# A change to a kernel

A Trainium2 kernel in raw Bass. Each change is traced through the code before it is run; then its result is given, and at the end why.

## The inputs

The reference program's inputs, by name, type and shape:

~~~text
L0_attn_x: float32 [16, 256, 128]
L0_attn_h_filter: float32 [4, 128]
L0_attn_g_filter: float32 [4, 128]
L0_attn_h_synth: float32 [4, 128]
L0_attn_g_synth: float32 [4, 128]
L0_attn_norm_gamma: float32 [128]
L0_attn_norm_beta: float32 [128]
L0_ffn_ln1_w: float32 [4, 128]
L0_ffn_ln2_w: float32 [4, 128]
L0_ffn_wq: float32 [4, 128, 1024]
L0_ffn_wk: float32 [4, 128, 256]
L0_ffn_wv: float32 [4, 128, 256]
L0_ffn_wo: float32 [4, 1024, 128]
L0_ffn_wr: float32 [4, 128, 8]
L0_ffn_wg: float32 [4, 8, 128, 256]
L0_ffn_wu: float32 [4, 8, 128, 256]
L0_ffn_wd: float32 [4, 8, 256, 128]
L0_c: float32 [16, 128]
L0_wmod: float32 [128, 768]
~~~

## The kernel

This version passes the check below. Parts that the changes do not touch are left out, as marked.

~~~python
from contextlib import ExitStack
import numpy as np
import concourse.bass as bass
from concourse import mybir
F32 = mybir.dt.float32
F32R = mybir.dt.float32r
BF16 = mybir.dt.bfloat16
U32 = mybir.dt.uint32
ALU = mybir.AluOpType
ACT = mybir.ActivationFunctionType
AX = mybir.AxisListType.X
P = 128
B, S, C = 16, 256, 128
NT = B * S // P
ST = S // P
L, NH, NKV, HD, FF, NE = 4, 16, 4, 64, 256, 8
TAPS = 4
LH = 8
EPS = 1e-5
ATTN_EPS = 1e-6
NEG = -8.0e9
SCALE = HD ** -0.5
NIT = L * B
HB = 8
NB = NIT // HB
CAP = HB * S
PT = 20
HS = 2 * PT + 2
FULL_AFTER = 6
FULL_TILES = (2 * S * FULL_AFTER - NE * (P - 1)) // P
# ... lines 31 to 36 stand in the diff
K_ID, K_MASK, K_BD, K_IOTA, K_COS, K_SIN, K_TRI, K_BASE, K_FULL, K_UPTO, K_TILE, K_END = (
    0, 128, 384, 512, 520, 776, 1032, 1160, 1168, 1184, 1248, 1249)
def shape_constants():
    pos = np.arange(S, dtype=np.float32)
    inv = (1.0 / np.float32(10000.0) ** (np.arange(0, HD, 2, dtype=np.float32) / np.float32(HD))).astype(np.float32)
# ... lines 42 to 74 left out
    def take(self, *shape):
        n = int(np.prod(shape))
        ap = self.t[:, self.at:self.at + n]
        self.at += n
        assert self.at <= self.size, self.at
        if len(shape) == 2:
            ap = ap.rearrange("p (a b) -> p a b", a=shape[0])
        if len(shape) == 3:
            ap = ap.rearrange("p (a b c) -> p a b c", a=shape[0], b=shape[1])
        if len(shape) == 4:
            ap = ap.rearrange("p (a b c d) -> p a b c d", a=shape[0], b=shape[1], c=shape[2])
        return ap
def half_step_places():
    at = {}
    even, dense = (0, 1, 2, 3, 5, 6), range(8)
    for b in range(NB):
        if b == 0:
            plan = ((1, dense), (2, dense), (3, dense), (4, dense), (5, even), (6, (0, 1, 2, 3)))
        elif b < NB - 1:
# ... lines 94 to 96 left out
        places = [(HB * (b + 1) + u, p) for u, ps in plan for p in ps]
# ... lines 98 to 100 left out
        assert len(places) == HS or b == NB - 1
# ... lines 102 to 106 left out
def number_slots(half_steps, placed):
    s, t, u = {}, {}, {}
    def moe(b, hs, gates):
        m = hs // 2
        g = b * PT + m
        if hs % 2 == 0:
            if m < PT:
                u["rows", g] = len(u)
            if m > 0:
                u["gated", g - 1] = len(u)
        else:
            if m < PT:
# ... lines 119 to 123 left out
        if (it, p) in half_steps:
            moe(*half_steps[it, p], u)
    def scores(it, q):
        for i in range(4):
            s["head", it, q, i] = len(s)
# ... lines 129 to 135 left out
    for it in range(-1, NIT + 1):
        now, coming, old = 0 <= it < NIT, it + 1 < NIT, it >= 1
# ... lines 138 to 152 left out
        if coming:
# ... lines 154 to 157 left out
        if coming:
# ... lines 159 to 163 left out
        if coming:
# ... lines 165 to 174 left out
        if coming:
# ... lines 176 to 181 left out
    for hs in range(placed, HS):
        moe(NB - 1, hs, s)
    return s, t, u
def bass_program(nc, I, out):
    ctx = ExitStack()
    with ctx:
        ARENA_AT, SIZE = 20480, 52200
        arena = Arena(nc.alloc_sbuf_tensor_at("arena", [P, SIZE], F32, offset=ARENA_AT), SIZE)
# ... lines 190 to 196 left out
        rows_out = [nc.dram_tensor(f"rows_out{h}", (ROWS, C), F32, kind="Internal").ap() for h in range(2)]
# ... lines 198 to 207 left out
        psum = ctx.enter_context(nc.psum_tensor("psum", [P, 8, 512], F32))
        sems = {}
        def sem(name):
            if name not in sems:
                sems[name] = ctx.enter_context(nc.semaphore(name))
            return sems[name]
# ... lines 214 to 232 left out
        arena.at = at_wq
# ... lines 234 to 236 left out
        arena.at = shared
# ... lines 238 to 253 left out
        share = arena.take(2, NT)
# ... lines 255 to 281 left out
        is_now = arena.take(NE)
        tile_done = arena.take(1)
        dead_at_end = arena.at
        to_turn = arena.take(N_QK, 512)
        turned_part = arena.take(N_QK, 512)
# ... lines 287 to 293 stand in the diff
        probsT = arena.take(8, 3 * P)
        oT = arena.take(NH // 2, S)
        h_hi = take_tensor("h_hi", S)
        h_lo = take_tensor("h_lo", S)
        w_raw = arena.take(3 * FF)
# ... lines 299 to 301 left out
        X_RING, W_RING, Y_RING = 3, 2, 3
        x_rows = arena.take(X_RING, 2, C)
        y_rows = arena.take(Y_RING, 2, C)
# ... lines 305 to 323 left out
        arena.at = at_routed
# ... lines 325 to 332 left out
        arena.at = norm_end
# ... lines 334 to 337 left out
        rows = arena.take(5, C)
# ... lines 339 to 346 left out
        arena.at = at_xc
# ... lines 348 to 358 left out
        arena.at = dead_at_end
        x1_last = arena.take(NT, C)
        LAST_RING = 4
        back_last = arena.take(LAST_RING, ST, 2, C)
        assert arena.at <= dead_at_end + 2 * N_QK * 512 + 2 * (2 + NH // 2) * S
        def zero_piece(rows, q):
            n = ZERO_ROWS * C
            return rows.rearrange("(p r) c -> p (r c)", p=P)[:, q * n:(q + 1) * n]
# ... lines 367 to 377 left out
        half_steps, placed = half_step_places()
        S_AT, T_AT, U_AT = number_slots(half_steps, placed)
# ... lines 380 to 390 left out
        def u_is_full(eng, key):
            eng.wait_ge(sem("u_full"), U_AT[key] + 1)
        def s_was_read(eng, key):
            eng.wait_ge(sem("s_free"), S_AT[key] + 1)
# ... lines 395 to 397 left out
            eng.wait_ge(sem("u_free"), U_AT[key] + 1)
        def y_stored(eng, pairs):
            for k in range(Y_RING):
                at_least(eng, f"y_rows_out{k}", 32 * ((pairs - k + Y_RING - 1) // Y_RING))
        LAST_LOOP_PAIR = (NB - 1) * PT + placed // 2
# ... lines 403 to 408 stand in the diff
        def gate_banks(g):
            first = min(gate_bank(g, 0), gate_bank(g, 1))
            return slice(first, first + 2)
        def gate_is_full(eng, g):
            if drains(g):
                s_is_full(eng, ("gate", g, 1))
            else:
                u_is_full(eng, ("gate", g, 1))
# ... lines 417 to 433 left out
        def _(sp):
# ... lines 435 to 456 left out
            def zero(rows):
                for q in range(ZERO_PIECES):
                    sp.dma_start(zero_piece(rows, q), zeros).then_inc(sem("rows_zeroed"), 16)
# ... lines 460 to 474 left out
            load(norm_kept, rows[0:B, 0:4, :].rearrange("p k c -> p (k c)"), "norm_stored")
            load(gb_kept, rows[0:B, 4, :], "norm_stored")
# ... lines 477 to 480 left out
            for a in rows_out:
# ... lines 482 to 504 left out
                        c = k * QK_COLS + (s - NE) * QK_PIECE
                        load(wqk_kept[l + 1][:, c:c + QK_PIECE], w[:, 0:QK_PIECE], "w_stored")
            def load_wqk(l):
                s_is_full(sp, ("qk", l * B - 1, N_QK - 1))
                sp.wait_ge(sem("w_stored"), pieces_stored(l * (NE + 2)))
                for k, w in enumerate((wqk_hi.bitcast(F32), wqk_lo.bitcast(F32))):
# ... lines 511 to 518 stand in the diff
                elif m < others_from(b):
                    table, i = more_tiles, 2 * (m - FULL_PT) + j
                else:
                    table, i = other_tiles, 2 * (m - others_from(b)) + j
                sp.load([row_reg[j], expert_reg[j]], table[i:i + 1, 0:2])
            def tile_rows(j):
# ... lines 525 to 527 left out
            def fetch(b, m):
                g = b * PT + m
                if m == 0:
                    sp.wait_ge(sem("full_tiles_ready"), b + 1)
                    for k in range(2):
                        sp.wait_ge(sem(f"rows_sent{k}"), 64 * (HB * b + FULL_AFTER) // 2)
                    sp.wait_ge(sem("w_stored"), pieces_stored(b // 2 * (NE + 2) + NE))
                if b == NB - 1 and m == FULL_PT:
                    sp.wait_ge(sem("more_tiles_ready"), 1)
                    for k in range(2):
                        sp.wait_ge(sem(f"rows_sent{k}"), 64 * (HB // 2 * b + (MORE_AFTER + 1 - k) // 2))
                if m == others_from(b):
                    sp.wait_ge(sem("other_tiles_ready"), b + 1)
                    for k in range(2):
                        sp.wait_ge(sem(f"rows_sent{k}"), 64 * (HB // 2) * (b + 1))
                if g >= X_RING:
                    u_is_full(sp, ("rows", g - X_RING))
# ... lines 545 to 552 left out
            def fetch_down(b, m):
                g = b * PT + m
# ... lines 555 to 560 left out
            def put_back(b, m):
                g = b * PT + m
                if m == 0 and b >= 2:
                    sp.wait_ge(sem("rows_back"), 64 * HB * (b - 1))
                for j in range(2):
# ... lines 566 to 568 left out
                    sp.dma_start(rows_out[b % 2][tile_rows(j), :], y_rows[:, g % Y_RING, j, :]) \
                        .then_inc(sem(f"y_rows_out{g % Y_RING}"), 16)
            def tile_set(b, k):
                late = b == NB - 1 and k == others_from(b)
                if k < PT and not late:
                    fetch(b, k)
                if 1 <= k <= PT:
# ... lines 576 to 583 left out
            def turn_halves(it, units):
                s_was_read(sp, ("qk", it, units[-1]))
# ... lines 586 to 595 left out
            for it in range(NIT):
# ... lines 597 to 611 left out
                for p in range(8):
# ... lines 613 to 616 left out
                    if p == 3 and it % HB == HB - 1 and it > HB:
                        begin(it // HB)
                    if p == 3 and it + 1 < NIT:
# ... lines 620 to 622 left out
                    if p == 6 and it == HB:
                        begin(0)
                    if p == 6 and it + 1 < NIT:
                        turn_halves(it + 1, range(N_QK1, N_QK))
            s_is_full(sp, ("head", NIT - 1, 3, 3))
# ... lines 628 to 632 left out
            for k in range((half_steps[NIT, 0][1] + 4) // 2, PT + 3):
                tile_set(NB - 1, k)
# ... lines 635 to 641 left out
        def _(pe):
# ... lines 643 to 728 left out
            def weigh(it, q, i):
# ... lines 730 to 732 left out
                def head(h, tile):
# ... lines 734 to 814 left out
            def turn_rows(g):
                pe.wait_ge(sem(f"x_rows_in{g % X_RING}"), 32 * (g // X_RING + 1))
                u_is_free(("rows", g))
                for j in range(2):
                    mm = T.transpose(psum[:, u_bank(("rows", g)), j * P:(j + 1) * P], x_rows[:, g % X_RING, j, :], ident)
                mm.then_inc(sem("u_full"), 1)
            def gate_and_up(g):
                pe.wait_ge(sem(f"gu_in{g % W_RING}"), 32 * (g // W_RING + 1))
                u_was_read(pe, ("rows", g))
                for j in range(2):
                    key = ("gate", g, j)
                    if drains(g):
                        at_least(pe, "s_free", S_AT[key] - S_RING + 1)
# ... lines 828 to 835 left out
            def turn_gated(g):
                if drains(g):
                    s_was_read(pe, ("gate", g, 1))
# ... lines 839 to 861 left out
            def moe(b, hs):
                m = hs // 2
                g = b * PT + m
                if hs % 2 == 0:
                    if m < PT:
# ... lines 867 to 869 left out
                else:
                    if m < PT:
# ... lines 872 to 877 left out
            for it in range(-1, NIT + 1):
                now, coming, old = 0 <= it < NIT, it + 1 < NIT, it >= 1
# ... lines 880 to 894 left out
                if coming:
# ... lines 896 to 899 left out
                if coming:
# ... lines 901 to 905 left out
                if coming:
# ... lines 907 to 916 left out
                if coming:
# ... lines 918 to 923 left out
            for hs in range(placed, HS):
                moe(NB - 1, hs)
        @block.scalar
        def _(act):
            A = nc.scalar
            act.wait_ge(sem("pool_const"), 2)
            for name in ACT_FROM_ONE:
                A.copy(done_flags[:, 0:1], done_flags[:, 5:6]).then_inc(sem(name), 1)
                act.wait_ge(sem(name), 1)
            act.wait_ge(sem("c_in"), 16)
            A.activation(scT, cT, ACT.Silu).then_inc(sem("silu_c"), 1)
            for q in range(4):
                act.wait_ge(sem("centred"), q + 1)
                A.activation(sq[:, tiles_of(q), :], xc_a[:, tiles_of(q), :], ACT.Square).then_inc(sem("squared"), 1)
            act.wait_ge(sem("hp_zeroed"), 1)
            act.wait_ge(sem("mod_copied"), 1)
            for b in range(B):
                act.wait_ge(sem("xcT_mm"), b + 1)
                A.activation(hp[b // LATE][:, b % LATE, 1:S + 1], psum[:, 2 + b % 4, 0:S], ACT.Identity,
                             bias=modcol[:, 0, b:b + 1], scale=modcol[:, 1, b:b + 1]).then_inc(sem("hp_ready"), 1)
            act.wait_ge(sem("wqk_raw_in"), 16)
            act.wait_ge(sem("small_in"), 32)
            A.copy(wqk_hi, wqk).then_inc(sem("wqk_hi_ready"), 1)
            act.wait_ge(sem("qmin_ready"), 2)
            A.activation(rden, rden, ACT.Exp).then_inc(sem("qexp_ready"), 1)
            act.wait_ge(sem("v_tok_mm"), 1)
            for h in range(2):
                A.copy(v_tok[:, 4 * h:4 * h + 4, :].rearrange("p a b -> p (a b)"), psum[:, 4 + h, :]) \
                    .then_inc(sem("v_tok_ready"), 1)
            act.wait_ge(sem("numden_mm"), 2)
            A.copy(second_num.rearrange("p b n -> p (b n)"), psum[:, 3, :])
            A.copy(second_den.rearrange("p b n -> p (b n)"), psum[:, 5, :]).then_inc(sem("second_copied"), 1)
            for b in range(LATE):
                act.wait_ge(sem("yt_mm"), b + 1)
                A.copy(x[:, ST * b:ST * b + ST, :].rearrange("p a b -> p (a b)"),
                       psum[:, [0, 1, 6, 7][b % 4], 0:S]).then_inc(sem("yt_copied"), 1)
            def copy_late(k):
                t_is_full(act, ("late", k))
                s = LATE + 2 * k
# ... lines 963 to 973 stand in the diff
                for i in range(4):
                    key = ("probs", it, q, i)
                    t_is_full(act, key)
                    A.copy(probsT[:, 4 * (q % 2) + i, :], psum[:, t_bank(key), 0:3 * P]).then_inc(sem("t_free"), 1)
            def copy_v(it):
                t_is_full(act, ("v", it))
                A.copy(v.rearrange("p t c -> p (t c)"), psum[:, t_bank(("v", it)), :]).then_inc(sem("t_free"), 1)
            def copy_h(it):
                t_is_full(act, ("h", it))
                ln = lnw[:, 0, it // B:it // B + 1]
                A.mul(h_hi, psum[:, t_bank(("h", it)), 0:S], ln)
                A.mul(hT, psum[:, t_bank(("h", it)), 0:S], ln).then_inc(sem("t_free"), 1)
            def squares(it, k, mean_of, name):
                for t in range(ST):
                    ins = A.activation(junk[:, k, t, :], x[:, it % B * ST + t, :], ACT.Square, scale=C ** -0.5,
                                       accum_out=mean_of[:, t:t + 1])
                ins.then_inc(sem(name), 1)
            def square_rows(it):
                if it < B:
                    act.wait_ge(sem("x_started"), it + 1)
                if it >= B:
                    act.wait_ge(sem("x_ready"), it - B + 1)
                squares(it, 0, ms, "ms_ready")
            def scale_rows(it):
                act.wait_ge(sem("rstd_ready"), it + 1)
                for t in range(ST):
                    ins = A.mul(z[:, t, :], x[:, it % B * ST + t, :], rstd[:, t:t + 1])
                ins.then_inc(sem("z_ready"), 1)
# ... lines 1002 to 1004 left out
            def scale_routed(it):
                act.wait_ge(sem("rstd2_ready"), it + 1)
                at_least(act, f"rows_sent{it % 2}", 64 * (it // 2))
                for t in range(ST):
                    ins = A.mul(z2[:, it % 2, t, :], x[:, it % B * ST + t, :], rstd2[:, t:t + 1])
                ins.then_inc(sem("z2_ready"), 1)
            def copy_routed(it):
                t_is_full(act, ("routed", it))
                A.mul(h2T, psum[:, t_bank(("routed", it)), 0:S], lnw[:, 1, it // B:it // B + 1]).then_inc(sem("t_free"), 1)
            def copy_logits(it):
                t_is_full(act, ("logits", it))
                A.copy(logits.rearrange("p t e -> p (t e)"), psum[:, t_bank(("logits", it)), 0:ST * NE]) \
                    .then_inc(sem("t_free"), 1)
            def copy_ranks(it):
                t_is_full(act, ("ranks", it))
                A.copy(ranks.rearrange("p t e -> p (t e)"), psum[:, t_bank(("ranks", it)), 0:(ST + 1) * NE]) \
                    .then_inc(sem("t_free"), 1)
            def share_out(it):
                act.wait_ge(sem("gap_ready"), it + 1)
                A.activation(half_tanh, gap, ACT.Tanh, scale=0.5).then_inc(sem("tanh_ready"), 1)
            def round_piece(it):
                if it in PIECES:
# ... lines 1027 to 1030 left out
                    A.copy(w_hi[:, cols], w_raw[:, cols]).then_inc(sem("w_hi_ready"), 1)
            def round_rows(g):
                u_is_full(act, ("rows", g))
                l = g // PT // 2
                A.mul(xT_hi, psum[:, u_bank(("rows", g)), 0:2 * P], lnw[:, 1, l:l + 1]).then_inc(sem("xT_hi_ready"), 1)
            def open_gate(g):
                gate_is_full(act, g)
                A.activation(th, psum[:, gate_banks(g), 0:FF], ACT.Tanh, scale=0.5).then_inc(sem("th_ready"), 1)
            def round_gated(g):
                u_is_full(act, ("gated", g))
                A.copy(hh_hi, psum[:, u_bank(("gated", g)), :]).then_inc(sem("hh_hi_ready"), 1)
            def copy_y(g):
                t_is_full(act, ("y", g))
                at_least(act, f"y_rows_out{g % Y_RING}", 32 * (g // Y_RING))
                A.mul(y_rows[:, g % Y_RING, :, :].rearrange("p t c -> p (t c)"), psum[:, t_bank(("y", g)), 0:2 * P], 0.5) \
                    .then_inc(sem("t_free"), 1)
            def moe(b, hs):
                m = hs // 2
                g = b * PT + m
                if hs % 2 == 0:
                    if m < PT:
# ... lines 1052 to 1054 left out
                else:
                    if m < PT:
                        open_gate(g)
            def moe_end(b, hs):
                if hs % 2 == 1 and hs > 1:
                    copy_y(b * PT + hs // 2 - 1)
# ... lines 1061 to 1066 left out
            for it in range(-1, NIT + 1):
                now, coming, old = 0 <= it < NIT, it + 1 < NIT, it >= 1
# ... lines 1069 to 1078 left out
                if coming:
# ... lines 1080 to 1083 left out
                if coming:
# ... lines 1085 to 1089 left out
                if coming:
# ... lines 1091 to 1127 left out
            for hs in range(placed, HS):
                moe(NB - 1, hs)
                moe_end(NB - 1, hs)
        @block.gpsimd
        def _(pool):
            G = nc.gpsimd
            G.memset(minus_half, -0.5).then_inc(sem("pool_const"), 1)
            G.memset(done_flags[:, 5:8], 0.0).then_inc(sem("pool_const"), 1)
            pool.wait_ge(sem("pool_const"), 2)
            for name in POOL_FROM_ONE:
                G.memset(done_flags[:, 1:2], 0.0).then_inc(sem(name), 1)
                pool.wait_ge(sem(name), 1)
            for h in range(2):
                for a, n in ((hp, S), (low1, S // 2), (high1, S // 2), (low2, S // 4), (high2, S // 4)):
                    G.memset(a[h][:, :, 0:1], 0.0)
                    ins = G.memset(a[h][:, :, n + 1:a[h].shape[-1]], 0.0)
            ins.then_inc(sem("hp_zeroed"), 1)
            G.memset(zeros, 0.0).then_inc(sem("zeros_ready"), 1)
            pool.wait_ge(sem("zeros_ready"), 1)
            for q in range(4):
                pool.wait_ge(sem("var_ready"), q + 1)
                G.tensor_tensor(rstd0[:, tiles_of(q)], var[:, tiles_of(q)], minus_half, ALU.pow) \
                    .then_inc(sem("rstd0_ready"), 1)
            def norm_root(s, k):
                pool.wait_ge(sem("norm_var"), 2 * s + k + 1)
                G.tensor_tensor(norm_rstd[:, k, :], norm_var[:, k, :], minus_half[:, 0:ST], ALU.pow) \
# ... lines 1154 to 1157 left out
            def gather(it):
                if it % HB == 0:
                    last = (it // HB - 1) * PT
                    for k in range(Y_RING):
                        pool.wait_ge(sem(f"y_rows_out{k}"), 32 * ((last - k + Y_RING - 1) // Y_RING))
                if it > B:
                    pool.wait_ge(sem("x_ready"), it - B)
                for t in range(ST):
                    for j in range(2):
                        G.indirect_dma_start(back[:, t, j, :], None, rows_out[it // HB % 2],
                                             bass.IndirectOffsetOnAxis(place_of[:, it % B * ST + t, j:j + 1], 0)) \
                            .then_inc(sem("rows_back"), 16)
            def root(it):
                pool.wait_ge(sem("ms_ready"), it + 1)
                G.tensor_scalar(ms, ms, EPS, None, ALU.add).then_inc(sem("ms_safe"), 1)
                pool.wait_ge(sem("ms_safe"), it + 1)
                G.tensor_tensor(rstd, ms, minus_half[:, 0:ST], ALU.pow).then_inc(sem("rstd_ready"), 1)
            def root_routed(it):
                pool.wait_ge(sem("ms2_ready"), it + 1)
                G.tensor_scalar(ms2, ms2, EPS, None, ALU.add).then_inc(sem("ms2_safe"), 1)
                pool.wait_ge(sem("ms2_safe"), it + 1)
                G.tensor_tensor(rstd2, ms2, minus_half[:, 0:ST], ALU.pow).then_inc(sem("rstd2_ready"), 1)
            def scatter(it):
# ... lines 1181 to 1183 left out
                b = it // HB
                if it % HB == 0 and b >= 2:
                    u_is_full(pool, ("rows", (b - 1) * PT - 1))
                for t in range(ST):
                    for j in range(2):
                        G.indirect_dma_start(rows_in[b % 2],
                                             bass.IndirectOffsetOnAxis(place_of[:, it % B * ST + t, j:j + 1], 0),
                                             z2[:, it % 2, t, :], None).then_inc(sem(f"rows_sent{it % 2}"), 16)
            def normalise(it, q):
                pool.wait_ge(sem("rinv_ready"), 4 * it + q + 1)
                r = rinv[:, q, :].rearrange("p (i t) -> p i t", t=2)
                for t in range(2):
                    a = probs[:, q, :, 0:P] if t == 0 else probs[:, q, :, P:3 * P]
                    ins = G.tensor_tensor(a, a, r[:, :, t:t + 1].broadcast_to([P, 4, P * (t + 1)]), ALU.mult)
                ins.then_inc(sem("probs_ready"), 1)
            def low_piece(it):
                if it in PIECES:
                    pool.wait_ge(sem("w_hi_ready"), PIECES.index(it) + 1)
                    cols = slice(0, 3 * FF if is_expert(it) else QK_PIECE)
                    G.tensor_tensor(w_lo[:, cols], w_raw[:, cols], w_hi[:, cols].bitcast(F32), ALU.subtract) \
                        .then_inc(sem("w_lo_ready"), 1)
            def rope_adds(it, units):
                pool.wait_ge(sem(f"turned_in{units[0]}"), 32 * (it + 1))
                for u in units:
                    G.tensor_tensor(keys_and_queries(it, u), keys_and_queries(it, u), turned_part[:, u, :], ALU.add) \
                        .then_inc(sem("rope_done"), 1)
            for it in range(-1, NIT + 1):
                now, coming, old = 0 <= it < NIT, it + 1 < NIT, it >= 1
# ... lines 1212 to 1215 left out
                if it >= 2:
                    scatter(it - 2)
                if coming:
                    root(it + 1)
                if now and it + 3 < B:
# ... lines 1221 to 1227 stand in the diff
                if now:
                    normalise(it, 1)
                    low_piece(it)
                if coming:
                    rope_adds(it + 1, range(N_QK1))
                if it == -1:
                    norm_root(it + 3, 0)
                if now:
                    normalise(it, 2)
                if B <= it + 2 < NIT and (it + 2) % HB == 0:
                    gather(it + 2)
# ... lines 1239 to 1256 stand in the diff
            class Steps:
                def __init__(self, name, base):
                    self.name, self.base, self.n = name, base, 0
                def __call__(self, ins):
                    ins.then_inc(sem(self.name), 1)
# ... lines 1262 to 1271 left out
            def centre(q):
# ... lines 1273 to 1275 left out
                step(V.tensor_scalar(mean[:, t], mean[:, t], 1.0 / C, None, ALU.mult))
                V.tensor_tensor(xc_a[:, t, :], x_in[:, t, :], per_row(mean[:, t]), ALU.subtract) \
                    .then_inc(sem("centred"), 1)
            def variance(q):
# ... lines 1280 to 1282 left out
                V.tensor_scalar(var[:, t], var[:, t], 1.0 / C, EPS, ALU.mult, ALU.add).then_inc(sem("var_ready"), 1)
            def divide(q):
                t = tiles_of(q)
                dve.wait_ge(sem("rstd0_ready"), q + 1)
                V.tensor_tensor(xc_a[:, t, :], xc_a[:, t, :], per_row(rstd0[:, t]), ALU.mult) \
# ... lines 1288 to 1293 left out
            def norm_rows():
                dve.wait_ge(sem("rows_in"), 32)
                rt = rtmp[0:B]
                rw = rows[0:B]
                for src, dst in ((0, rt[:, 2, :]), (3, rw[:, 4, :])):
                    g = psum[0:B, 1, src * C:(src + 1) * C]
                    step(V.tensor_copy(rt[:, 3, :], g))
                    step(V.scalar_tensor_tensor(rt[:, 0, :], rt[:, 3, :], -1.0, rt[:, 3, :], ALU.mult, ALU.max))
                    step(V.tensor_scalar(rt[:, 0, :], rt[:, 0, :], 0.25, None, ALU.max))
                    step(V.tensor_scalar(rt[:, 1, :], rt[:, 3, :], 0.0, 2.0, ALU.is_ge, ALU.mult))
                    step(V.scalar_tensor_tensor(dst, rt[:, 1, :], -1.0, rt[:, 0, :], ALU.add, ALU.mult))
                step(V.tensor_tensor(rw[:, 0, :], rt[:, 2, :], gamma_beta[0:B, 0, :], ALU.mult))
                step(V.tensor_tensor(rw[:, 1, :], rt[:, 2, :], gamma_beta[0:B, 1, :], ALU.mult))
# ... lines 1307 to 1331 left out
            def analyse(src, dst, f, n):
                for k in range(TAPS):
                    a = src[:, :, k:k + 2 * n - 1:2]
                    tap = filt[:, f, k:k + 1]
                    if k == 0:
                        step(V.tensor_scalar(dst, a, tap, None, ALU.mult))
                    else:
                        step(V.scalar_tensor_tensor(dst, a, tap, dst, ALU.mult, ALU.add))
# ... lines 1340 to 1360 left out
            for g in range(4):
                zs = zsum[:, 4 * g:4 * g + 4].rearrange("p (b a) -> p b a", a=1).broadcast_to([P, 4, P])
                step(V.tensor_tensor(zmat[:, 4 * g:4 * g + 4, :], bd4, zs, ALU.mult))
            analyse(hp[1], inner(high1[1], S // 2), 1, S // 2)
            dve.wait_ge(sem("q_tok_mm"), 1)
            for h in range(2):
                ins = V.tensor_copy(q_tok[:, 4 * h:4 * h + 4, :].rearrange("p a b -> p (a b)"), psum[:, 2 + h, :])
            ins.then_inc(sem("q_tok_ready"), 1)
            analyse(low1[0], inner(high2[0], D), 1, D)
            dve.wait_ge(sem("kv_mm"), 1)
            for g in range(4):
                bank, odd, b0 = [6, 7, 0, 1][g], g // 2, 8 * (g % 2)
                ins = V.tensor_tensor(kvm[:, b0 + odd:b0 + odd + 7:2, :],
                                      psum[:, bank, :].rearrange("p (a c) -> p a c", a=4), bd4, ALU.mult)
            ins.then_inc(sem("kvz_ready"), 1)
            analyse(low1[1], inner(high2[1], D), 1, D)
            def synthesise(src, f, dst, n, start, sides=(0, 1)):
# ... lines 1378 to 1380 left out
                for side in sides:
                    o = dst[:, :, side:side + 2 * n - 1:2]
                    for k, (a, tap) in enumerate(terms[side]):
                        base = o if k or start is None else start[:, :, side:side + 2 * n - 1:2]
                        if k == 0 and start is None:
                            step(V.tensor_scalar(o, a, tap, None, ALU.mult))
                        else:
                            step(V.scalar_tensor_tensor(o, a, tap, base, ALU.mult, ALU.add))
# ... lines 1389 to 1394 left out
            def attended(h, num, den, rd):
                step(V.tensor_scalar(rd, den, ATTN_EPS, None, ALU.add))
                step(V.reciprocal(rd, rd))
                step(V.tensor_tensor(inner(low2[h], D), num, rd, ALU.mult))
# ... lines 1399 to 1403 left out
            def norm_statistics(s, k):
# ... lines 1405 to 1411 left out
                step(V.tensor_scalar(norm_mean[:, k, :], norm_mean[:, k, :], 1.0 / C, None, ALU.mult))
                step(V.tensor_tensor(xs, src, per_row(norm_mean[:, k, :]), ALU.subtract))
                for t in range(ST):
                    ins = V.tensor_tensor_reduce(norm_junk[:, k, t, :], xs[:, t, :], xs[:, t, :], 1.0 / C, EPS,
                                                 ALU.mult, ALU.add, norm_var[:, k, t:t + 1])
                ins.then_inc(sem("norm_var"), 1)
            def norm_apply(s, k):
# ... lines 1419 to 1423 left out
                for t in range(ST):
                    ins = V.scalar_tensor_tensor(xs[:, t, :], xs[:, t, :], norm_rstd[:, k, t:t + 1], coeff[:, 2 * k, :],
                                                 ALU.mult, ALU.mult)
                step(ins)
                ins = V.tensor_tensor(xs, xs, coeff[:, 2 * k + 1:2 * k + 2, :].broadcast_to([P, ST, C]), ALU.add)
                if k == 0:
                    step(ins)
# ... lines 1431 to 1433 left out
                else:
                    ins.then_inc(sem("x_started"), 1)
# ... lines 1436 to 1449 left out
            def combine(it):
                dve.wait_ge(sem("rows_back"), 64 * (it - B + 1))
                for j in range(2):
                    for t in range(ST):
                        tile = it % B * ST + t
                        ins = V.scalar_tensor_tensor(x[:, tile, :], back[:, t, j, :], share[:, j, tile:tile + 1],
                                                     x[:, tile, :], ALU.mult, ALU.add)
                    step(ins)
                xv = x[:, rows_of(it), :]
                V.tensor_scalar(xv, xv, 100.0, -100.0, ALU.min, ALU.max).then_inc(sem("x_ready"), 1)
            def rope(it, units):
                def by_table(dst, u, table):
                    return V.tensor_tensor(dst.rearrange("p (i s) -> p i s", i=2),
                                           psum[:, s_bank(("qk", it, u)), :].rearrange("p (i s) -> p i s", i=2),
                                           table.rearrange("p (i s) -> p i s", i=1).broadcast_to([P, 2, S]), ALU.mult)
                for u in units:
# ... lines 1466 to 1468 left out
                    by_table(keys_and_queries(it, u), u, cosT).then_inc(sem("s_free"), 1)
            def low_h(it):
                t_was_read(dve, ("h", it))
                V.tensor_tensor(h_lo, hT, h_hi.bitcast(F32), ALU.subtract).then_inc(sem("h_lo_ready"), 1)
            def mask_and_max(it, q):
                for i in range(4):
# ... lines 1475 to 1487 stand in the diff
            def copy_o(it, q):
                u_is_full(dve, ("o", it, q))
                V.tensor_copy(oT[:, 2 * q:2 * q + 2, :].rearrange("p a b -> p (a b)"), psum[:, u_bank(("o", it, q)), :]) \
                    .then_inc(sem("u_free"), 1)
            def update_x(it):
                s_is_full(dve, ("out", it))
                xv = x[:, rows_of(it), :]
                V.tensor_tensor(xv, xv, psum[:, s_bank(("out", it)), 0:S].rearrange("p (t c) -> p t c", t=ST), ALU.add) \
                    .then_inc(sem("s_free"), 1)
                s_was_read(dve, ("out", it))
                V.tensor_scalar(xv, xv, 100.0, -100.0, ALU.min, ALU.max).then_inc(sem("x_mid_ready"), 1)
            def choose(it):
                t_was_read(dve, ("logits", it))
                for t in range(ST):
                    ins = V.max(max8[:, t, :], logits[:, t, :])
                step(ins)
                V.tensor_tensor(gap.rearrange("p (t a) -> p t a", a=1), max8[:, :, 0:1], max8[:, :, 1:2],
                                ALU.subtract).then_inc(sem("gap_ready"), 1)
                for t in range(ST):
                    ins = V.max_index(idx8[:, t, :].bitcast(U32), max8[:, t, :], logits[:, t, :])
                step(ins)
                step(V.tensor_copy(idxf, idx8[:, :, 0:2].bitcast(U32)))
                io = iota8.rearrange("p (a e) -> p a e", a=1).broadcast_to([P, ST, NE])
                for j in range(2):
                    ins = V.tensor_tensor(pick[:, j], io, idxf[:, :, j:j + 1].broadcast_to([P, ST, NE]), ALU.is_equal)
                step(ins)
                V.tensor_tensor(chosen_bf[:, :, :], pick[:, 0], pick[:, 1], ALU.add).then_inc(sem("chosen_ready"), 1)
            def route(it):
                if it % HB == 0:
                    step(V.tensor_copy(filled, region))
                dve.wait_ge(sem("tanh_ready"), it + 1)
                V.tensor_scalar(share[:, 0, rows_of(it)], half_tanh, 0.5, 0.5, ALU.mult, ALU.add)
                V.tensor_scalar(share[:, 1, rows_of(it)], half_tanh, -0.5, 0.5, ALU.mult, ALU.add)
# ... lines 1521 to 1524 left out
                for j in range(2):
                    ins = V.tensor_tensor(spots[:, j], pick[:, j], spot, ALU.mult)
                step(ins)
# ... lines 1528 to 1530 left out
                if it % HB == FULL_AFTER - 1:
                    lay_out_tiles(it // HB, True, True)
                if it == NIT - HB + MORE_AFTER - 1:
                    lay_out_tiles(it // HB, True, False)
                if it % HB == HB - 1:
                    lay_out_tiles(it // HB, False, False)
            def lay_out_tiles(b, full_ones, first):
                taken = float(FULL_TILES if first else 2 * MORE_PT)
# ... lines 1539 to 1546 left out
                if not first:
                    step(V.tensor_tensor(tiles_n, tiles_n, full_done, ALU.subtract))
                step(V.tensor_tensor(upto, tiles_n.rearrange("p (a e) -> p a e", a=1).broadcast_to([P, NE, NE]),
                                     consts[:, K_UPTO:K_UPTO + NE * NE].rearrange("p (a e) -> p a e", a=NE), ALU.mult))
                step(V.tensor_reduce(tiles_end, upto, AX, ALU.add))
                step(V.tensor_scalar(past, tiles_end, tile, None, ALU.is_le))
                if not first:
                    step(V.tensor_tensor(is_now, past_all[:, 0:NE], past_all[:, 1:NE + 1], ALU.subtract))
                    step(V.tensor_tensor(is_now, is_now, full_done, ALU.mult))
                    step(V.tensor_reduce(tile_done, is_now, AX, ALU.add))
                if full_ones:
                    step(V.tensor_tensor(full_start, tiles_end, tiles_n, ALU.subtract))
                    step(V.tensor_scalar(full_start, full_start, taken, None, ALU.min))
                    if first:
# ... lines 1561 to 1566 left out
                step(V.tensor_tensor(past_n, past, tiles_n, ALU.mult))
                step(V.tensor_reduce(tile_first, past_n, AX, ALU.add))
                step(V.scalar_tensor_tensor(tile_f[:, 0:1], tile_e, float(CAP // P), tile, ALU.mult, ALU.add))
                step(V.tensor_tensor(tile_f[:, 0:1], tile_f[:, 0:1], tile_first, ALU.subtract))
                if not first:
                    step(V.tensor_tensor(tile_f[:, 0:1], tile_f[:, 0:1], tile_done, ALU.add))
                V.tensor_scalar(tile_f[:, 0:1], tile_f[:, 0:1], float(P), None, ALU.mult)
                step(V.tensor_scalar(tile_f[:, 1:2], tile_e, float(NE - 1), float(P), ALU.min, ALU.mult))
                if b >= 2:
                    step(V.tensor_scalar(tile_f[:, 1:2], tile_f[:, 1:2], float(b // 2 * NE * P), None, ALU.add))
                if full_ones and not first:
                    V.tensor_copy(more_tiles, tile_f).then_inc(sem("more_tiles_ready"), 1)
                elif full_ones:
                    if b > 0:
                        y_stored(dve, (b - 1) * PT + FULL_PT)
                    V.tensor_copy(full_tiles, tile_f).then_inc(sem("full_tiles_ready"), 1)
                else:
                    y_stored(dve, b * PT)
                    V.tensor_copy(other_tiles, tile_f).then_inc(sem("other_tiles_ready"), 1)
            def low_rows(g):
                dve.wait_ge(sem("xT_hi_ready"), g + 1)
                l = g // PT // 2
                V.scalar_tensor_tensor(xT_lo, psum[:, u_bank(("rows", g)), 0:2 * P], lnw[:, 1, l:l + 1],
                                       xT_hi.bitcast(F32), ALU.mult, ALU.subtract).then_inc(sem("u_free"), 1)
            def gate(g):
                dve.wait_ge(sem("th_ready"), g + 1)
                step(V.scalar_tensor_tensor(opened, th, 1.0, psum[:, gate_banks(g), 0:FF], ALU.add, ALU.mult))
                V.tensor_tensor(gated, opened, psum[:, gate_banks(g), FF:2 * FF], ALU.mult) \
                    .then_inc(sem("s_free" if drains(g) else "u_free"), 2)
# ... lines 1596 to 1599 left out
            def moe(b, hs):
                m = hs // 2
                g = b * PT + m
                if hs % 2 == 0:
                    if m < PT:
# ... lines 1605 to 1607 left out
                elif m < PT:
# ... lines 1609 to 1613 left out
            for it in range(-1, NIT + 1):
                now, coming, old = 0 <= it < NIT, it + 1 < NIT, it >= 1
                if now:
                    mask_and_max(it, 0)
                if old:
                    invert(it - 1, 3)
                place(it, 0)
                if old:
# ... lines 1622 to 1628 stand in the diff
                    mask_and_max(it, 1)
                    invert(it, 0)
                if now and it + 3 < B:
                    norm_statistics(it + 3, 0)
                if it + 2 < B:
# ... lines 1634 to 1643 left out
                if coming:
# ... lines 1645 to 1649 left out
                if coming:
# ... lines 1651 to 1661 left out
                if coming:
# ... lines 1663 to 1665 left out
                if old:
                    route(it - 1)
                place(it, 7)
                if it == -1:
                    norm_statistics(it + 3, 0)
# ... lines 1671 to 1687 stand in the diff
                V.tensor_tensor(x1q, x1q, xq, ALU.add).then_inc(sem("out_ready"), 1)
# ... lines 1689 to 1696 stand in the diff
    import concourse.bacc as _bacc
    from concourse.bass_utils import run_bass_kernel_spmd as _run
    nc = _bacc.Bacc("TRN2", target_bir_lowering=False, num_devices=1)
    k = shape_constants()
    given = {n: inputs[n] for n in ("L0_attn_x", "L0_wmod", "L0_attn_norm_gamma", "L0_attn_norm_beta",
# ... lines 1702 to 1724 left out
~~~

## The check

Each version is built for the chip and then run in the instruction-level simulator with its race detector on. The run must end, and the outputs must be finite and agree with the reference within bounds. A version can fail by a data race, a semaphore race, a deadlock, NaN or inf, wrong values, a read of memory that it has not written, or a refusal by the build. The simulator fills memory that was never written with NaN and refuses most reads of bytes that still belong to an earlier tile.

## Change 1, to the kernel above

~~~diff
--- before.py
+++ after.py
@@ -31,6 +31,7 @@
 FULL_PT = FULL_TILES // 2
 assert FULL_TILES == 2 * FULL_PT
 MORE_AFTER = FULL_AFTER + 1
+EARLY = 3
 MORE_PT = (2 * S * MORE_AFTER - NE * (P - 1)) // P // 2 - FULL_PT
 ROWS = NE * CAP + NE * P
 QK_COLS = (NH + NKV) * HD
@@ -287,7 +288,6 @@
         QKT = [arena.take(2 + NH // 2, S) for _ in range(2)]
         v = arena.take(ST, NKV * HD)
         probs = arena.take(4, 4, 3 * P)
-        rowmax = arena.take(4, 8)
         negmax = arena.take(4, 8)
         rowsum = arena.take(4, 8)
         rinv = arena.take(4, 8)
@@ -403,6 +403,8 @@
         assert placed % 2 == 0 and S_AT["gate", LAST_LOOP_PAIR, 0] % 2 == 0
         def drains(g):
             return g >= LAST_LOOP_PAIR
+        def others_from(b):
+            return FULL_PT + (MORE_PT if b == NB - 1 else 0)
         def gate_bank(g, j):
             key = ("gate", g, j)
             return s_bank(key) if drains(g) else u_bank(key)
@@ -511,8 +513,6 @@
                     load(w, wqk_kept[l][:, k * QK_COLS:(k + 1) * QK_COLS], "wqk_in")
             row_reg = [sp.alloc_register(f"row_{j}") for j in range(2)]
             expert_reg = [sp.alloc_register(f"expert_{j}") for j in range(2)]
-            def others_from(b):
-                return FULL_PT + (MORE_PT if b == NB - 1 else 0)
             def tile_place(b, m, j):
                 if m < FULL_PT:
                     table, i = full_tiles, 2 * m + j
@@ -963,11 +963,12 @@
                 A.copy(x[:, ST * s:ST * (s + 2), :].rearrange("p a b -> p (a b)"), psum[:, t_bank(("late", k)), :]) \
                     .then_inc(sem("t_free"), 1)
             def exps(it, q, heads=range(4)):
-                act.wait_ge(sem("negmax_ready"), 4 * it + q + 1)
                 for k in range(2 * heads[0], 2 * heads[-1] + 2):
                     i, t = k // 2, k % 2
+                    if t == 0:
+                        s_was_read(act, ("head", it, q, i))
                     a = probs[:, q, i, 0:P] if t == 0 else probs[:, q, i, P:3 * P]
-                    ins = A.activation(a, a, ACT.Exp, bias=negmax[:, q, k:k + 1], accum_out=rowsum[:, q, k:k + 1])
+                    ins = A.activation(a, a, ACT.Exp, bias=negmax[:, q, k:k + 1], scale=-1.0, accum_out=rowsum[:, q, k:k + 1])
                 if heads[-1] == 3:
                     ins.then_inc(sem("exp_done"), 1)
             def copy_probs(it, q):
@@ -1221,7 +1222,7 @@
                     norm_root(it + 3, 0)
                 if now:
                     normalise(it, 0)
-                if B <= it + 2 < NIT and (it + 2) % HB != 0:
+                if B <= it + 2 < NIT + EARLY and (it + 2) % HB != 0:
                     gather(it + 2)
                 if old:
                     root_routed(it - 1)
@@ -1239,18 +1240,19 @@
                 if coming:
                     rope_adds(it + 1, range(N_QK1, N_QK))
             scatter(NIT - 1)
-            for s in range(B):
-                if s % HB == 0:
-                    last = (NB - 1 + s // HB) * PT
-                    for k in range(Y_RING):
-                        pool.wait_ge(sem(f"y_rows_out{k}"), 32 * ((last - k + Y_RING - 1) // Y_RING))
-                if s >= LAST_RING:
-                    pool.wait_ge(sem("x_final"), s - LAST_RING + 1)
+            for s in range(EARLY, B):
+                n = s - EARLY
+                if s < HB:
+                    u_is_full(pool, ("rows", (NB - 1) * PT + others_from(NB - 1) + 1 + n))
+                if s == HB:
+                    y_stored(pool, NB * PT)
+                if n >= LAST_RING:
+                    pool.wait_ge(sem("x_final"), n - LAST_RING + 1)
                 for t in range(ST):
                     for j in range(2):
-                        G.indirect_dma_start(back_last[:, s % LAST_RING, t, j, :], None, rows_out[s // HB],
+                        G.indirect_dma_start(back_last[:, n % LAST_RING, t, j, :], None, rows_out[s // HB],
                                              bass.IndirectOffsetOnAxis(place_of[:, s * ST + t, j:j + 1], 0)) \
-                            .then_inc(sem(f"last_back{s % LAST_RING}"), 16)
+                            .then_inc(sem(f"last_back{n % LAST_RING}"), 16)
         @block.vector
         def _(dve):
             V = nc.vector
@@ -1475,13 +1477,10 @@
                     key = ("head", it, q, i)
                     s_is_full(dve, key)
                     V.tensor_tensor_reduce(probs[:, q, i, 0:P], psum[:, s_bank(key), 0:P], mask[:, P:2 * P],
-                                           SCALE, -3.0e38, ALU.add, ALU.max, rowmax[:, q, 2 * i:2 * i + 1])
+                                           -SCALE, 3.0e38, ALU.add, ALU.min, negmax[:, q, 2 * i:2 * i + 1])
                     V.tensor_tensor_reduce(probs[:, q, i, P:3 * P], psum[:, s_bank(key), P:3 * P], mask,
-                                           SCALE, -3.0e38, ALU.add, ALU.max,
-                                           rowmax[:, q, 2 * i + 1:2 * i + 2]).then_inc(sem("s_free"), 1)
-                s_was_read(dve, ("head", it, q, 3))
-                V.tensor_scalar(negmax[:, q, :], rowmax[:, q, :], -1.0, None, ALU.mult) \
-                    .then_inc(sem("negmax_ready"), 1)
+                                           -SCALE, 3.0e38, ALU.add, ALU.min,
+                                           negmax[:, q, 2 * i + 1:2 * i + 2]).then_inc(sem("s_free"), 1)
             def invert(it, q):
                 dve.wait_ge(sem("exp_done"), 4 * it + q + 1)
                 V.reciprocal(rinv[:, q, :], rowsum[:, q, :]).then_inc(sem("rinv_ready"), 1)
@@ -1622,7 +1621,7 @@
                     copy_o(it - 1, 2)
                 if it + 2 < B:
                     norm_statistics(it + 2, 1)
-                if coming and it + 1 >= B:
+                if B <= it + 1 < NIT + EARLY:
                     combine(it + 1)
                 place(it, 1)
                 if now:
@@ -1671,17 +1670,21 @@
                     norm_apply(it + 3, 0)
                     second_half(it)
             def finish(s):
-                k = s % LAST_RING
-                dve.wait_ge(sem(f"last_back{k}"), 64 * (s // LAST_RING + 1))
+                n = s - EARLY
+                k = n % LAST_RING
                 xq = x[:, s * ST:(s + 1) * ST, :]
-                for j in range(2):
-                    for t in range(ST):
-                        tile = s * ST + t
-                        ins = V.scalar_tensor_tensor(x[:, tile, :], back_last[:, k, t, j, :], share[:, j, tile:tile + 1],
-                                                     x[:, tile, :], ALU.mult, ALU.add)
-                    step(ins)
-                V.tensor_scalar(xq, xq, 100.0, -100.0, ALU.min, ALU.max).then_inc(sem("x_final"), 1)
-                dve.wait_ge(sem("x_final"), s + 1)
+                if n < 0:
+                    dve.wait_ge(sem("x_ready"), NIT - B + s + 1)
+                else:
+                    dve.wait_ge(sem(f"last_back{k}"), 64 * (n // LAST_RING + 1))
+                    for j in range(2):
+                        for t in range(ST):
+                            tile = s * ST + t
+                            ins = V.scalar_tensor_tensor(x[:, tile, :], back_last[:, k, t, j, :],
+                                                         share[:, j, tile:tile + 1], x[:, tile, :], ALU.mult, ALU.add)
+                        step(ins)
+                    V.tensor_scalar(xq, xq, 100.0, -100.0, ALU.min, ALU.max).then_inc(sem("x_final"), 1)
+                    dve.wait_ge(sem("x_final"), n + 1)
                 step(V.tensor_tensor(xq, xq, gb_rows[:, s:s + 1, :].broadcast_to([P, ST, C]), ALU.mult))
                 dve.wait_ge(sem(f"x1_back{s // HB}"), 16)
                 x1q = x1_last[:, s * ST:(s + 1) * ST, :]
@@ -1689,8 +1692,13 @@
             for hs in range(placed, HS):
                 moe(NB - 1, hs)
                 n = hs - placed
-                if n % 3 == 2 and n // 3 < HB:
-                    finish(n // 3)
+                if n == 0:
+                    combine(NIT + EARLY - 1)
+                if n in (2, 4, 6):
+                    finish(n // 2 - 1)
+                first = 2 * (others_from(NB - 1) - placed // 2) + 5
+                if n >= first and (n - first) % 2 == 0 and EARLY + (n - first) // 2 < HB:
+                    finish(EARLY + (n - first) // 2)
             for s in range(HB, B):
                 finish(s)
 def kernel(**inputs):
~~~

### Trace

1. The hunks in order.
 - Constants: `EARLY = 3` added.
 - Arena: `rowmax` (32 floats per partition) removed, so later takes move down.
 - `others_from` moves out of the SP block to function level.
 - `exps`: the wait on `negmax_ready` becomes a per-head wait on `s_free`; `scale=-1.0` added.
 - Pool loop: the bound of the first `gather` rises to `NIT + EARLY`.
 - Pool tail: gathers into `back_last` start at s = 3, are ring-indexed by n = s - 3, and have new waits.
 - `mask_and_max`: scale negated, min instead of max, accumulator straight into `negmax`; the DVE wait and negate go.
 - DVE loop: the bound of `combine` rises to `NIT + EARLY`.
 - `finish`: sequences 0 to 2 take `x_ready`; the rest take `last_back` with n.
 - DVE tail: `combine(66)` at n = 0 and a new timetable for `finish`.

2. Arithmetic of the softmax. The buffer now holds a = -SCALE*(s + mask), and the accumulator starts at 3.0e38 and takes the minimum, so `negmax` = -max(SCALE*(s + mask)). The Trainium skill's ScalarE page states that ACTIVATE computes func(scale*in + bias), so ACT gives exp(-a + negmax), the same shifted exponent as before. A masked element has a near +1e9, and exp of about -1e9 is 0. Columns agree: 2i and 2i+1 are written, and k = 2i + t is read. The values close.

3. Can ACT read `negmax` or `probs` before they are written? The second reduce of head i carries `.then_inc(sem("s_free"), 1)`, and ACT waits for `S_AT[key] + 1` at t = 0 of each head. The t = 0 reduce stands ahead of it in the DVE queue, which the PSUM page calls strict FIFO. Every printed increment of `s_free` is on DVE: heads, `rope`, `update_x`, and `gate` by 2. Splitting `heads` into ranges still waits for each head. The order of `S_AT` rests partly on lines left out, but `s_was_read` already uses that count.

4. Can DVE overwrite `negmax[:, q]`, or ACT overwrite `rowsum[:, q]`, too early? `invert(it-1, q)` waits on DVE for `exp_done` >= 4*(it-1)+q+1, and stands before `mask_and_max(it, q)`; for q = 3, `invert(it - 1, 3)` is at the top of the trip. So the earlier exponentials are finished before the rewrite. ACT's new exponentials wait on an `s_free` raised after that invert. Both directions close.

5. Space and names. The arena shrinks by 128 bytes per partition. `x1_last` plus `back_last` still take 4096 + 2048 = 6144 floats from `dead_at_end`, whose start precedes the removed take. `others_from` is defined at function level before the engine blocks, so SP, Pool and DVE can all use it. No fault here.

6. Which `gather` calls does the Pool loop now make? There are two call sites:
 - the changed one: `if B <= it + 2 < NIT + EARLY and (it + 2) % HB != 0:`
 - the later, unchanged one: `if B <= it + 2 < NIT and (it + 2) % HB == 0:`

 NIT = 4*16 = 64, HB = 8, B = 16.
 - it = 14: argument 16, multiple of 8, below 64; the second site issues gather(16).
 - it = 38: argument 40; the second site issues it.
 - it = 61: argument 63; the first site issues it.
 - it = 62: argument 64. The first site refuses because 64 % 8 = 0; the second refuses because 64 < 64 is false. Neither issues gather(64).
 - it = 63: argument 65; the first site issues it.
 - it = 64, the last trip: argument 66; the first site issues it.

 Does another printed line issue gather(64)? The tail starts at `range(EARLY, B)`, uses `back_last`, and raises `last_back`, not `rows_back`. Lines 1212 to 1215 of the loop are left out, but the diff leaves them alone. In the earlier version the tail fetched all sixteen last sequences itself, and its `combine` stopped at 63, so an extra gather(64) there had no consumer. The printed lines show 48 gathers, 16 to 63, before 65 is reached.

7. What does DVE wait for? At it = 63, `if B <= it + 1 < NIT + EARLY:` gives `combine(64)`, which does `dve.wait_ge(sem("rows_back"), 64 * (it - B + 1))`, that is 64*49 = 3136. Each gather is ST*2 = 4 DMAs of 16, so 64. Gathers 16 to 63 give 48*64 = 3072. DVE is 64 short.

8. Could gather(65) fill the gap by accident, turning this into wrong values? It would raise `rows_back` to 3136, with sequence 1's rows in `back`. But it begins with `if it > B: pool.wait_ge(sem("x_ready"), it - B)`, that is `x_ready` >= 49. `x_ready` rises by one at the end of each `combine`; combines 16 to 63 give 48. The forty-ninth comes from combine(64), which is standing in step 7. So Pool waits for DVE, and DVE waits for Pool's DMA. The other raised bound, `combine(65)`, lies behind the stuck one. The cycle does not depend on timing.

9. Is DVE certain to reach combine(64), and Pool gather(65)? Up to trip 62 both loops make the calls of the earlier version. At it = 61 Pool issues gather(63), whose `x_ready` wait is 47 and is met by combine(62); combine(63) at it = 62 waits for 3072 and gets it. Trip 63 is then entered on both engines, and no printed line lets either pass. If something else blocked first, that would also be a hang.

10. Other effect of the missing call. The `y_rows_out` waits for block 6 stand only under `if it % HB == 0`, with last = 7*20 = 140 pairs for argument 64. gather(65) and gather(66) would therefore read `rows_out[0]` without that explicit wait. That could be a DRAM race, but neither gets past its `x_ready` wait, so it is not met.

11. Tail, briefly. FULL_TILES = (3072 - 1016)//128 = 16, so FULL_PT = 8. MORE_PT = 20//2 - 8 = 2, so `others_from(7)` = 10. The waits on ("rows", 140 + 11 + n) for n = 0 to 4 reach pair 155, below 160, so the keys lie within the block. `last_back` and `finish` use the same n: n = 0 waits 64, n = 4 waits 128, and n = 12, the last, waits 256, matching four gathers into slot 0. `x_final` counts from n too. The timetable against PE cannot be fully followed with `placed` set in left-out lines, but it comes after the stop.

12. Weighing. The softmax rewrite closes by the per-head `s_free` wait and by `exp_done`. The fault met first, and on every schedule, is the missing gather(64): the second call site still has `< NIT`. DVE stands at `rows_back` >= 3136 with 3072 delivered, and Pool stands at `x_ready` >= 49 with 48 delivered. The forecast is a deadlock in trip 63.

Verdict before the run: it deadlocks (chance of passing: 3 in 100).

### Result

The version deadlocked.

~~~text
DeadlockException: Deadlock detected!
simulate(): machine quiescent with 32 timeline(s) still parked — deadlock:
  core 0 I-10347: parked on SemWait { wait: SyncWait { sync_type: semaphore, id: 139, ant_name: Some("u_full"), wait_mode: sem_ge_imm, wait_value: Some(816), wait_reg: None }, receive_overhead_ns: 0 }
  core 0 I-32327: parked on SemWait { wait: SyncWait { sync_type: semaphore, id: 179, ant_name: Some("u_free"), wait_mode: sem_ge_imm, wait_value: Some(812), wait_reg: None }, receive_overhead_ns: 12 }
  core 0 I-41368: parked on SemWait { wait: SyncWait { sync_type: semaphore, id: 125, ant_name: Some("s_free"), wait_mode: sem_ge_imm, wait_value: Some(1395), wait_reg: None }, receive_overhead_ns: 8 }
  core 0 I-44985: parked on SemWait { wait: SyncWait { sync_type: semaphore, id: 207, ant_name: Some("rinv_ready"), wait_mode: sem_ge_imm, wait_value: Some(253), wait_reg: None }, receive_overhead_ns: 35 }
[cut]
~~~

## Trying a fix

Steps 6 and 7 found it. `rinv_ready` 253 = 4*63 + 1 is Pool in `normalise(63, 0)`, ahead of step 8's `gather(65)`; its `invert(63, 0)` stands behind DVE's `combine(64)`. DVE's own line is not among those shown; the message is cut.

~~~diff
--- before.py
+++ after.py
@@ -1236,5 +1236,5 @@
                 if now:
                     normalise(it, 2)
-                if B <= it + 2 < NIT and (it + 2) % HB == 0:
+                if B <= it + 2 < NIT + EARLY and (it + 2) % HB == 0:
                     gather(it + 2)
                 if coming:
~~~

Trip 62 now issues `gather(64)`, which brings `rows_back` to 3136 and waits for all 140 pairs through block 6, as the later gathers from `rows_out[0]` need. Its `x_ready` wait of 48 is met by `combine(63)`, so its increments follow the counted ones. Gathers 65 and 66 then alternate with their combines. The main risk is the untested tail: the reuse of `back_last` space and the `finish` timetable rest partly on left-out lines. Chance of passing: 85 in 100.

The patched version passed the check.

The run confirms that `gather(64)` was the missing call and that the tail, left in doubt by the forecast, passes in the simulator; the patched version was not run on a chip. The patch cures the fault: it supplies the call and the `y_rows_out` waits, and gives up no part of the change. Both `gather` sites in Pool's loop now have the same bound, and no other printed place needs it.

## Why change 1 failed

The rule is a count: every call that waits for a running total needs each producer call up to that total, and a producer split over two sites by a remainder test has two bounds to keep in step. Before the change both `gather` sites and `combine` ended at `NIT`, so 48 gathers fed 48 combines, and the tail counted on its own semaphores.

With the patched bound, 51 gathers match `combine(66)`'s 64 * 51 = 3264. The unsatisfied wait is in the code, so a chip would hang too (not run); the Trainium skill's page on debugging hangs lists unsatisfiable semaphore waits as a cause.

The trace in hindsight. The forecast was right, and steps 6 and 7 decided it.

Step 12 is false in "Pool stands at `x_ready` >= 49". In Pool's loop `normalise(it, 0)` comes before the changed `gather(it + 2)`, so at trip 63 Pool stops there, at the parked `rinv_ready` 253, and never reaches gather(65). Step 10's conclusion that the race is not met holds, since neither call is reached. Step 9 misses it too: it takes entering trip 63 as enough for Pool to reach gather(65), and does not weigh the `normalise(63, 0)` that stands before that call. The count of 48 in step 8 is right.

The missing `y_rows_out` wait of step 10 is gone in the patched version, whose gather(64) makes it. Steps 3 and 11 leaned on left-out lines; the passing run supports them in the simulator only.

To carry over. When a loop's calls are split over two sites by a remainder test and one bound is raised, walk every new index through both sites and compare the total with the consumer's wait. Then read the stuck engine's program in order to find which wait it meets first.
